# A change to a kernel

A Trainium2 kernel in raw Bass. Each change is traced through the code before it is run; then its result is given, and at the end why.

## The inputs

The reference program's inputs, by name, type and shape:

~~~text
x: float32 [4, 512, 256]
ctx_1024: float32 [4, 512, 256]
g_xattn: float32 [1]
g_ffn: float32 [1]
L0_ffn_gate_w: float32 [16, 256]
L0_ffn_up_w: float32 [16, 1024, 256]
L0_ffn_up_b: float32 [16, 1024]
L0_ffn_gw: float32 [16, 1024, 256]
L0_ffn_gb: float32 [16, 1024]
L0_ffn_down_w: float32 [16, 256, 1024]
L0_ffn_down_b: float32 [16, 256]
L0_ffn_sh_gate_w: float32 [512, 256]
L0_ffn_sh_up_w: float32 [512, 256]
L0_ffn_sh_down_w: float32 [256, 512]
~~~

## The kernel

This version passes the check below. Parts that the changes do not touch are left out, as marked.

~~~python
import concourse.bass as bass
from concourse import mybir
from contextlib import ExitStack
F32 = mybir.dt.float32
BF16 = mybir.dt.bfloat16
I32 = mybir.dt.int32
F16 = mybir.dt.float16
F32R = mybir.dt.float32r
ALU = mybir.AluOpType
ACT = mybir.ActivationFunctionType
P = 128
B, S, D = 4, 512, 256
# ... lines 13 to 16 left out
W = S // NK
CELL = W + 1
PAD = 32
STEPS = S + NK
HALF = 16
RING = 2 * HALF
CHUNKS = STEPS // RING
# ... lines 24 to 48 left out
def weight_place(wt, q, part):
    if q < 8:
        m, kc, half = q // 4, (q % 4) // 2, q % 2
        return wt[:, part, m, kc * F + half * 512:kc * F + (half + 1) * 512]
    return wt[:, part, 2, (q - 8) * 512:(q - 7) * 512]
# ... lines 54 to 65 left out
def prepare_distances(nc, h):
    ctx = ExitStack()
    with ctx:
        sb = lambda name, shape, dt=F32: ctx.enter_context(nc.sbuf_tensor(name, shape, dt))
        sem = lambda name: ctx.enter_context(nc.semaphore(name))
# ... lines 71 to 85 left out
        bank = [ctx.enter_context(nc.psum_tensor(f"pA{i}", [P, 512], F32)) for i in range(8)]
# ... lines 87 to 149 left out
            nc.vector.memset(h["tiny"][:, :], TINY)
            dve.wait_ge(pidx_ready, 1)
            link(nc.vector.tensor_scalar(out=pidx[:, 1:2], in0=pidx[:, 0:1], scalar1=NK - 1, scalar2=None, op0=ALU.bitwise_and))
            link(nc.vector.tensor_scalar(out=bcol[:, 0:1], in0=pidx[:, 1:2], scalar1=0.0, scalar2=BIG, op0=ALU.is_equal, op1=ALU.mult))
            link(nc.vector.tensor_scalar(out=h["first_block"][:, :], in0=pidx[:, 1:2], scalar1=0.0, scalar2=None, op0=ALU.is_equal))
            link(nc.vector.tensor_scalar(out=h["not_first"][:, :], in0=pidx[:, 1:2], scalar1=0.0, scalar2=None, op0=ALU.not_equal))
            link(nc.vector.tensor_copy(h["block_id"][:, :], pidx[:, 1:2]))
            link(nc.vector.tensor_scalar(out=h["last_block"][:, :], in0=pidx[:, 1:2], scalar1=float(NK - 1), scalar2=None, op0=ALU.is_equal))
            dve.wait_ge(x_in, 16)
            for i in range(NT):
                last = nc.vector.bn_stats(bnst[:, i, :], X[:, i, :])
            link(last)
            for i in range(NT):
                last = nc.vector.bn_aggr(mv[:, i, :], bnst[:, i, :])
            link(last)
            nc.vector.tensor_scalar(out=sd[:, 0, :], in0=mv[:, :, 1], scalar1=EPS, scalar2=None, op0=ALU.add).then_inc(var_ready, 1)
            dve.wait_ge(root_ready, 1)
            dve.wait_ge(var_ready, 1)
            link(nc.vector.reciprocal(sd[:, 2, :], sd[:, 1, :]))
            link(nc.vector.tensor_tensor(out=sd[:, 3, :], in0=sd[:, 0, :], in1=sd[:, 2, :], op=ALU.mult))
            link(nc.vector.tensor_tensor(out=sd[:, 2, :], in0=sd[:, 3, :], in1=sd[:, 1, :], op=ALU.add))
            link(nc.vector.tensor_scalar(out=sd[:, 3, :], in0=sd[:, 2, :], scalar1=0.5, scalar2=None, op0=ALU.mult))
            link(nc.vector.reciprocal(sd[:, 2, :], sd[:, 3, :]))
            for i in range(NT):
                nc.vector.tensor_scalar(out=XN[:, i, :], in0=X[:, i, :], scalar1=mv[:, i, 0:1], scalar2=sd[:, 2, i:i + 1],
                                        op0=ALU.subtract, op1=ALU.mult).then_inc(xn_ready, 1)
            for g in range(KC * B):
                dve.wait_ge(x_T, g + 1)
                nc.vector.tensor_copy(XT[:, g % KC, g // KC, :], bank[4 + g % 4][:, :]).then_inc(x_Te, 1)
            for b in range(B):
                dve.wait_ge(bb_done, b + 1)
                nc.vector.tensor_copy(bbrow[0:1, b, :], bank[b][0:1, :]).then_inc(bb_ready, 1)
            nc.vector.tensor_copy(laid[:, :, 0], bcol[:, 0:1].to_broadcast([P, P]))
            for b in range(B):
                dve.wait_ge(d_done, b + 1)
                nc.vector.tensor_scalar(out=d2[:, b, :], in0=bank[4 + b][:, :], scalar1=aa[:, b * ST:b * ST + 1],
                                        scalar2=TINY, op0=ALU.add, op1=ALU.max).then_inc(d_evac, 1)
            dve.wait_ge(inv_ready, 1)
            dve.wait_ge(d_evac, B)
            link(nc.vector.tensor_tensor(out=XSQ[:, 0, :, :], in0=root, in1=root, op=ALU.mult))
            link(nc.vector.tensor_tensor(out=XSQ[:, 1, :, :], in0=d2, in1=XSQ[:, 0, :, :], op=ALU.subtract))
            link(nc.vector.tensor_tensor(out=XSQ[:, 0, :, :], in0=XSQ[:, 1, :, :], in1=half_inv, op=ALU.mult))
            nc.vector.tensor_tensor(out=root, in0=root, in1=XSQ[:, 0, :, :], op=ALU.add).then_inc(newton, 1)
            for g in (1, 3):
                dve.wait_ge(w_T, g + 1)
                nc.vector.tensor_copy(laid[:, :, 1 + 4 * g:5 + 4 * g].rearrange("p i w -> p w i"),
                                      bank[g][:, :].rearrange("p (w i) -> p w i", w=4)).then_inc(w_evD, 1)
        @block.tensor
        def _(pe):
            pe.wait_ge(ident_ready, 1)
            pe.wait_ge(c_in, 16)
            for g in range(KC * B):
                if g >= 4:
                    pe.wait_ge(c_Te, g - 3)
                for t in range(ST):
                    last = nc.tensor.transpose(bank[g % 4][:, t * P:(t + 1) * P],
                                               C[:, (g // KC) * ST + t, (g % KC) * P:(g % KC + 1) * P], ident[:, :])
                last.then_inc(c_T, 1)
            for g in range(KC * B):
                pe.wait_ge(xn_ready, (g // KC + 1) * ST)
                if g >= 4:
                    pe.wait_ge(x_Te, g - 3)
                for t in range(ST):
                    last = nc.tensor.transpose(bank[4 + g % 4][:, t * P:(t + 1) * P],
                                               XN[:, (g // KC) * ST + t, (g % KC) * P:(g % KC + 1) * P], ident[:, :])
                last.then_inc(x_T, 1)
            pe.wait_ge(ones_ready, 1)
            pe.wait_ge(c_Te, KC * B)
            for b in range(B):
                pe.wait_ge(sq_ready, KC * (b + 1))
                for kc in range(KC):
                    last = nc.tensor.matmul(bank[b][0:1, :], ones[:, 0:1], XSQ[:, kc, b, :], start=(kc == 0), stop=(kc == KC - 1))
                last.then_inc(bb_done, 1)
            pe.wait_ge(bb_ready, B)
            pe.wait_ge(x_Te, KC * B)
            distance_matmuls(nc, pe, h, bank, 0, d_done, lambda b: None)
            pe.wait_ge(newton, 1)
            distance_transposes(nc, h, bank, w_T)
def accumulate_costs(nc, h):
    ctx = ExitStack()
# ... lines 230 to 236 stand in the diff
        left0 = sb("left0", [P, 1])
        isup = sb("isup", [P, GR, W])
        points = [sb(f"points{i}", [P, W, 2, RING]) for i in range(2)]
        column = [sb(f"column{i}", [P, W, 2, RING]) for i in range(2)]
        leave = [sb(f"leave{i}", [P, W, RING + 1]) for i in range(2)]
        exit_ = sb("exit", [P, W, RING + 1])
        passed = sb("passed", [P, 2, RING])
        dexit_ring = [sb(f"dexit_ring{i}", [P, RING]) for i in range(2)]
        when = sb("when", [P, 2, STEPS])
        when0 = sb("when0", [P, 2, STEPS])
        tch, set_up = sem("tchB"), sem("set_upB")
        dist_in = [sem(f"dist_in{i}") for i in range(2)]
        rows_ready = [sem(f"rows_ready{i}") for i in range(2)]
        points_ready, first_ready, column_ready = sem("points_ready"), sem("first_ready"), sem("column_ready")
        leave_ready, leave_kept, exit_ready, exit_kept = sem("leave_ready"), sem("leave_kept"), sem("exit_ready"), sem("exit_kept")
        dleave, dexit, steps = h["dleave"], h["dexit"], h["steps"]
        d2, root, half_inv, laid, residual = h["d2"], h["root"], h["half_inv"], h["laid"], h["residual"]
        bank = [ctx.enter_context(nc.psum_tensor(f"pB{i}", [P, 512], F32)) for i in range(8)]
        d_done, d_evac, root_ready, newton, w_T, w_ev, d_out, log_ready = [sem(n) for n in (
            "d_doneB", "d_evacB", "root_readyB", "newtonB", "w_TB", "w_evB", "d_outB", "log_readyB")]
        nch = sem("nchB")
        PER = CHUNKS // ST
        dd = h["dd"]
        skew = bass.AP(dd.tensor, dd.offset, [[NK * DROWS * CELL, B], [(DROWS - 1) * CELL, NK], [1, DROWS * CELL]])
        block = ctx.enter_context(nc.Block())
        @block.sync
        def _(sp):
            def load(c):
                for hf in range(2):
                    sp.wait_ge(rows_ready[hf], c + 1)
                    sp.dma_start(dist[hf][:, :], skew[:, :, bass.ds((c * RING + (PAD + hf * HALF)) * CELL, HALF * CELL)])\
                        .then_inc(dist_in[hf], 16)
            sp.sem_inc(d_out, 16)
            with sp.Fori(0, ST) as it:
                sp.wait_ge(d_out, it * 16 + 16)
                for i in range(PER):
                    load(it * PER + i)
            load(CHUNKS - 1)
# ... lines 275 to 294 stand in the diff
                    nc.vector.tensor_tensor(out=dexit_ring[c_par][:, :], in0=exit_[:, W - 1, 1:RING + 1], in1=exit_[:, W - 1, 0:RING], op=ALU.subtract)
                    nc.vector.tensor_copy(exit_[:, 0:W - 1, 0], exit_[:, 0:W - 1, RING])
                elif x == 2:
                    dve.wait_ge(first_ready, c + 1)
                    col = column[1 - c_par]
                    nc.vector.tensor_tensor_scan(out=exit_[:, 0, 1:RING + 1], data0=col[:, 0, 0, :], data1=col[:, 0, 1, :],
                                                 initial=exit_[:, 0, 0:1], op0=ALU.max, op1=ALU.max)
                elif x == 5:
                    nc.vector.tensor_copy(exit_[:, W - 1:W, 0], exit_[:, W - 1:W, RING])
                elif w >= 1 and part == 0:
                    src = exit_[:, w - 1, 1:RING + 1]
                    nc.vector.tensor_tensor(out=passed[:, :, :], in0=pt[:, w, :, :],
                                            in1=bass.AP(src.tensor, src.offset, [list(src.ap[0]), [-1, 2], [1, RING]]), op=ALU.mult)
# ... lines 308 to 332 stand in the diff
                for u in range(RING):
                    hf = u // HALF
                    cur, prev = rows[:, u + 1, :], rows[:, u if u else RING, :]
# ... lines 336 to 346 stand in the diff
                    if u % HALF == 0:
                        dve.wait_ge(dist_in[hf], c * 16 + 16)
                    dve.wait_ge(tch, 2 * u + 1)
                    nc.vector.tensor_tensor_scan(out=cur, data0=upper[:, u, :], data1=dist[hf][:, (u % HALF) * CELL:(u % HALF + 1) * CELL],
                                                 initial=left0[:, :], op0=ALU.min, op1=ALU.add).then_inc(tch, 1)
                    aside(c, c_par, 2 * u + 1)
                    dve.wait_ge(tch, 2 * u + 2)
            nc.vector.memset(rows[:, :, :], BIG)
            for i in range(2):
                nc.vector.memset(points[i][:, :, :, :], 0.0)
                nc.vector.memset(leave[i][:, :, :], 0.0)
            nc.vector.memset(exit_[:, :, :], 0.0)
            nc.vector.memset(upper[:, :, :], BIG).then_inc(tch, 1)
            dve.wait_ge(tch, 1)
            nc.vector.tensor_scalar(out=rows[:, RING, 0:1], in0=h["first_block"][:, :], scalar1=-BIG, scalar2=BIG,
                                    op0=ALU.mult, op1=ALU.add).then_inc(tch, 1)
            dve.wait_ge(tch, 2)
            dve.wait_ge(set_up, 3)
            dve.sem_inc(rows_ready[0], 1)
            with dve.Fori(0, CHUNKS // 2) as n:
                for c_par in range(2):
                    chunk(n * 2 + c_par, c_par)
# ... lines 369 to 392 stand in the diff
            for n, it in enumerate(range(1, ST)):
                distance_matmuls(nc, pe, h, bank, it, d_done, lambda b: pe.wait_ge(d_evac, B * (n - 1) + b + 1) if n else None)
                pe.wait_ge(newton, n + 1)
                if n:
                    pe.wait_ge(w_ev, B * n)
                distance_transposes(nc, h, bank, w_T)
        @block.scalar
        def _(act):
            for n, it in enumerate(range(1, ST)):
                for b in range(B):
                    act.wait_ge(d_done, B * n + b + 1)
                    nc.scalar.activation(d2[:, b, :], bank[4 + b][:, :], ACT.Relu, bias=h["aa"][:, b * ST + it:b * ST + it + 1]).then_inc(d_evac, 1)
                act.wait_ge(d_evac, B * (n + 1))
                nc.scalar.activation(half_inv, d2, ACT.Ln, bias=h["tiny"][:, :]).then_inc(log_ready, 1)
                act.wait_ge(log_ready, n + 1)
                nc.scalar.activation(half_inv, half_inv, ACT.Exp, scale=-0.5, bias=h["lnhalf"][:, :])
                nc.scalar.activation(root, d2, ACT.Sqrt).then_inc(root_ready, 1)
                act.wait_ge(d_out, 16 * (n + 1))
                for g in range(4):
                    act.wait_ge(w_T, 4 * n + g + 1)
                    nc.scalar.activation(laid[:, :, 1 + 4 * g:5 + 4 * g].rearrange("p i w -> p w i"),
                                         bank[g][:, :].rearrange("p (w i) -> p w i", w=4), ACT.Copy).then_inc(w_ev, 1)
                act.wait_ge(w_ev, 4 * (n + 1))
                act.dma_start(dd[:, PAD + it * P:PAD + (it + 1) * P, :], laid).then_inc(d_out, 16)
        @block.gpsimd
        def _(pool):
            nc.gpsimd.iota(steps[:, :], pattern=[[1, STEPS]], base=0, channel_multiplier=0,
                           allow_small_or_imprecise_dtypes=True).then_inc(set_up, 1)
            for i in range(2):
                nc.gpsimd.memset(column[i][:, :, :, :], 0.0).then_inc(set_up, 1)
            pool.wait_ge(set_up, 3)
            nc.gpsimd.tensor_scalar(out=when[:, 0, :], in0=steps[:, :], scalar1=0.0, scalar2=None, op0=ALU.add).then_inc(set_up, 1)
            nc.gpsimd.tensor_scalar(out=when[:, 1, :], in0=steps[:, :], scalar1=-0.75, scalar2=None, op0=ALU.add).then_inc(set_up, 1)
            pool.wait_ge(set_up, 5)
            nc.gpsimd.tensor_scalar(out=when0[:, :, :], in0=when[:, :, :], scalar1=h["not_first"][:, :], scalar2=None, op0=ALU.mult).then_inc(set_up, 1)
            pool.wait_ge(set_up, 6)
            pool.sem_inc(first_ready, 1)
            pool.sem_inc(column_ready, 1)
            pool.sem_inc(leave_kept, 2)
            pool.sem_inc(exit_kept, 3)
            def entries(c, c_par):
                pool.wait_ge(points_ready, c + 2)
                at = lambda tab: tab[:, :, bass.ds(c * RING, RING)]
                nc.gpsimd.tensor_tensor(out=column[c_par][:, 0, :, :], in0=points[c_par][:, 0, :, :], in1=at(when0), op=ALU.mult).then_inc(first_ready, 1)
                nc.gpsimd.tensor_tensor(out=column[c_par][:, 1:W, :, :], in0=points[c_par][:, 1:W, :, :],
                                        in1=at(when).unsqueeze(1).to_broadcast([P, W - 1, 2, RING]), op=ALU.mult).then_inc(column_ready, 1)
            def keep(c, c_par):
                pool.wait_ge(exit_ready, c + 3)
                nc.gpsimd.tensor_copy(dexit[:, bass.ds(c * RING + RING, RING)], dexit_ring[c_par][:, :]).then_inc(exit_kept, 1)
                pool.wait_ge(leave_ready, c + 3)
                nc.gpsimd.tensor_tensor(out=dleave[:, :, bass.ds(c * RING + RING, RING)], in0=leave[c_par][:, :, 1:RING + 1],
                                        in1=leave[c_par][:, :, 0:RING], op=ALU.subtract).then_inc(leave_kept, 1)
            def refine(tile, b):
                pool.wait_ge(root_ready, tile)
                r, done = root[:, b, :], 4 * b
                if b:
                    pool.wait_ge(nch, done)
                nc.gpsimd.tensor_tensor(out=residual, in0=r, in1=r, op=ALU.mult).then_inc(nch, 1)
                pool.wait_ge(nch, done + 1)
                nc.gpsimd.tensor_tensor(out=residual, in0=d2[:, b, :], in1=residual, op=ALU.subtract).then_inc(nch, 1)
                pool.wait_ge(nch, done + 2)
                nc.gpsimd.tensor_tensor(out=residual, in0=residual, in1=half_inv[:, b, :], op=ALU.mult).then_inc(nch, 1)
                pool.wait_ge(nch, done + 3)
                nc.gpsimd.tensor_tensor(out=r, in0=r, in1=residual, op=ALU.add).then_inc(nch, 1)
                if b == B - 1:
                    pool.wait_ge(nch, 4 * B)
                    pool.sem_inc(newton, 1)
            def tile_chunks(n, next_tile):
                if next_tile:
                    pool.sem_clear(nch)
                for i in range(PER):
                    c = n * PER + i
                    entries(c, i % 2)
                    keep(c - 1, 1 - i % 2)
                    if next_tile and i < 2:
                        refine(n + 1, 2 * i)
                        refine(n + 1, 2 * i + 1)
            with pool.Fori(0, ST - 1) as n:
                tile_chunks(n, True)
            tile_chunks(ST - 1, False)
            entries(CHUNKS - 1, 0)
            keep(CHUNKS - 2, 1)
            keep(CHUNKS - 1, 0)
def trace_path(nc, h):
    ctx = ExitStack()
    with ctx:
        sb = lambda name, shape, dt=F32: ctx.enter_context(nc.sbuf_tensor(name, shape, dt))
        sem = lambda name: ctx.enter_context(nc.semaphore(name))
# ... lines 481 to 491 left out
        tch, span_ready, span_out, c_high = sem("tchC"), sem("span_ready"), sem("span_out"), sem("c_high")
        wn = sb("wnC", [P, WSIZE])
        full = sb("full", [P, 2, 512])
        bank = [ctx.enter_context(nc.psum_tensor(f"pC{i}", [P, 512], F32)) for i in range(2)]
# ... lines 496 to 498 left out
        def _(dve):
            n = [0]
            def link(ins):
                n[0] += 1
                ins.then_inc(tch, 1)
                dve.wait_ge(tch, n[0])
# ... lines 505 to 509 left out
            look(found[:, 0:1], step1[:, :], entry[:, :], dexit[:, RING:])
            link(nc.vector.tensor_scalar(out=dexit[:, :], in0=dexit[:, :], scalar1=not_last[:, :], scalar2=None, op0=ALU.mult))
            link(nc.vector.scalar_tensor_tensor(out=dexit[:, RING:RING + 1], in0=found[:, 0:1], scalar=last[:, :], in1=dexit[:, RING:RING + 1], op0=ALU.mult, op1=ALU.add))
            from_right = [min(k + 1, NK - 1) for k in range(NK)]
            with dve.Fori(0, NK // AT_ONCE) as _:
                dve.sem_clear(tch)
                for i in range(AT_ONCE):
                    nc.vector.stream_shuffle(entry[:, :], found[:, 0:1], from_right).then_inc(tch, 1)
                    dve.wait_ge(tch, 2 * i + 1)
                    nc.vector.scalar_tensor_tensor(out=junk[:, :], in0=step1[:, :], scalar=entry[:, :], in1=dexit[:, RING:], op0=ALU.is_le,
                                                   op1=ALU.mult, accum_out=found[:, 0:1]).then_inc(tch, 1)
                    dve.wait_ge(tch, 2 * i + 2)
            dve.sem_clear(tch)
# ... lines 523 to 526 left out
            for w in reversed(range(W)):
                look(at[:, w:w + 1], steps[:, :], at[:, w + 1:w + 2], dleave[:, w, RING:])
# ... lines 529 to 571 left out
def align(nc, h):
    ctx = ExitStack()
    with ctx:
        sb = lambda name, shape, dt=F32: ctx.enter_context(nc.sbuf_tensor(name, shape, dt))
        sem = lambda name: ctx.enter_context(nc.semaphore(name))
# ... lines 577 to 623 left out
        def _(pe):
            for n in range(2 * B):
                b, jp = n // 2, n % 2
                for j in range(2):
                    jt = 2 * jp + j
                    for it in range(ST):
                        if n == 0 and j == 0:
                            pe.wait_ge(path_ready, it + 1)
                        for part in range(2):
                            last = nc.tensor.matmul(acc[n][:, j * D:(j + 1) * D], path[:, it, b * S + jt * P:b * S + (jt + 1) * P],
                                                    parts[:, part, b * ST + it, :], start=(it == 0 and part == 0), stop=(it == ST - 1 and part == 1))
                last.then_inc(sums, 1)
def route(nc, h):
    ctx = ExitStack()
    with ctx:
        sb = lambda name, shape, dt=F32: ctx.enter_context(nc.sbuf_tensor(name, shape, dt))
        sem = lambda name: ctx.enter_context(nc.semaphore(name))
# ... lines 641 to 679 left out
        bank = [ctx.enter_context(nc.psum_tensor(f"pR{i}", [P, 512], F32)) for i in range(8)]
# ... lines 681 to 758 left out
        def _(dve):
# ... lines 760 to 841 left out
            nc.vector.tensor_tensor_scan(out=gtc[:, :], data0=gt[:, :], data1=zero[:, :], initial=0.0, op0=ALU.add, op1=ALU.add)
            link(nc.vector.tensor_tensor_scan(out=eqc[:, :], data0=eq[:, :], data1=zero[:, :], initial=0.0, op0=ALU.add, op1=ALU.add))
# ... lines 844 to 866 left out
            for g in range(2):
                eb = lambda ap: ap.rearrange("p (e b) -> p e b", e=8)
                part = lambda v: bank[2 + g][:, v * P:(v + 1) * P].rearrange("p (b e) -> p e b", e=8)
                link(nc.vector.tensor_copy(eb(idv[:, 0, :]), part(1)))
                link(nc.vector.scalar_tensor_tensor(out=eb(idv[:, 1, :]), in0=part(0), scalar=float(P), in1=eb(idv[:, 0, :]),
# ... lines 872 to 974 left out
def run_experts(nc, h):
    ctx = ExitStack()
    with ctx:
        sb = lambda name, shape, dt=F32: ctx.enter_context(nc.sbuf_tensor(name, shape, dt))
        sem = lambda name: ctx.enter_context(nc.semaphore(name))
# ... lines 980 to 1071 left out
        def target(q, k, part):
            return weight_place(wt[k], q, part) if q < WG else xgT[k][:, part, :, :].rearrange("p a b -> p (a b)")
# ... lines 1074 to 1195 left out
def build(nc, x, ctx_rows, g_xattn, g_ffn, gate_w, up_w, up_b, gw, gb, down_w, down_b, sh_gate_w, sh_up_w, sh_down_w, out):
# ... lines 1197 to 1203 left out
    with ctx:
# ... lines 1205 to 1216 left out
        with ExitStack() as attend:
            h["C"] = left(attend, "C", [P, NT, D])
            with ExitStack() as walk:
                h["dleave"] = left(walk, "dleave", [P, W, RING + STEPS])
                h["dexit"] = left(walk, "dexit", [P, RING + STEPS])
# ... lines 1222 to 1257 left out
~~~

## The check

Each version is built for the chip and then run in the instruction-level simulator with its race detector on. The run must end, and the outputs must be finite and agree with the reference within bounds. A version can fail by a data race, a semaphore race, a deadlock, NaN or inf, wrong values, a read of memory that it has not written, or a refusal by the build. The simulator fills memory that was never written with NaN and refuses most reads of bytes that still belong to an earlier tile. The race detector takes semaphore waits and drains, with what follows from them, as order. Queue order serves between TensorE's matmuls and transposes, except in the row-tile case below; on another engine it does not order a compute instruction's write after an earlier compute instruction's read, whatever the distance. It also counts as data races, when nothing orders them, two engines on one PSUM bank and 32-partition quadrant, reads included; two matmuls from different row tiles of one tiling mode into one bank and quadrant; and two Pool instructions in which different Q7 cores both read or both write the same 16 partitions, the cores being counted from each operand's start partition. A wait on an engine's compute instruction covers its earlier compute instructions. Most reads of SBUF or PSUM bytes last written under another tensor's name are refused, padding included.

## Change 1, to the kernel above

~~~diff
--- before.py
+++ after.py
@@ -230,7 +230,8 @@
     with ctx:
         sb = lambda name, shape, dt=F32: ctx.enter_context(nc.sbuf_tensor(name, shape, dt))
         sem = lambda name: ctx.enter_context(nc.semaphore(name))
-        GR = 4
+        GR = 8
+        EXIT0, LEAVE0 = 14, 25
         dist = [sb(f"dist{i}", [P, HALF * CELL]) for i in range(2)]
         rows = sb("rowsB", [P, RING + 1, CELL])
         upper = sb("upper", [P, RING, CELL])
@@ -275,20 +276,21 @@
         @block.vector
         def _(dve):
             def mark(c_par, slot):
-                g, part = (slot // 8 - 1) % (RING // GR), slot % 8
+                g, part = (slot // 16 - 1) % (RING // GR), slot % 16
                 lo = g * GR
-                pt = points[1 - c_par if slot < 8 else c_par]
+                pt = points[1 - c_par if slot < 16 else c_par]
                 diag, up, left = rows[:, lo:lo + GR, 0:W], rows[:, lo:lo + GR, 1:CELL], rows[:, lo + 1:lo + 1 + GR, 0:W]
                 out = lambda s: pt[:, :, s, lo:lo + GR].rearrange("p w t -> p t w")
-                if part == 0:
+                if part == 3:
                     nc.vector.tensor_tensor(out=isup[:, :, :], in0=up, in1=diag, op=ALU.is_lt)
-                if part == 1:
+                if part == 7:
                     nc.vector.tensor_tensor(out=out(0), in0=left, in1=upper[:, lo:lo + GR, 1:CELL], op=ALU.is_lt)
-                if part == 3:
+                if part == 11:
                     nc.vector.scalar_tensor_tensor(out=out(1), in0=isup[:, :, :], scalar=0.5, in1=out(0), op0=ALU.is_lt, op1=ALU.is_gt)
+                return part in (3, 7, 11)
             def leave_block(c, c_par, slot):
-                x = (slot - 8) % 64
-                pt = points[1 - c_par if slot >= 8 else c_par]
+                x = (slot - EXIT0) % 64
+                pt = points[1 - c_par if slot >= EXIT0 else c_par]
                 w, part = x // 4, x % 4
                 if x == 0:
                     dve.wait_ge(exit_kept, c + 1)
@@ -308,25 +310,24 @@
                 elif w >= 1 and part == 2:
                     nc.vector.tensor_tensor_scan(out=exit_[:, w, 1:RING + 1], data0=passed[:, 0, :], data1=passed[:, 1, :],
                                                  initial=exit_[:, w, 0:1], op0=ALU.max, op1=ALU.max)
+                return x % 2 == 0 or x == 5
             def leave_column(c, c_par, slot):
-                x = (slot - 17) % 64
-                new = 1 - c_par if slot >= 17 else c_par
-                if slot == 15:
+                x = (slot - LEAVE0) % 64
+                new = 1 - c_par if slot >= LEAVE0 else c_par
+                if slot == LEAVE0 - 2:
                     dve.wait_ge(leave_kept, c + 1)
                     nc.vector.tensor_copy(leave[1 - c_par][:, :, 0], leave[c_par][:, :, RING])
-                if x % 4:
-                    return
                 if x == 0:
                     dve.wait_ge(column_ready, c + 1)
-                w = x // 4
-                nc.vector.tensor_tensor_scan(out=leave[new][:, w, 1:RING + 1], data0=column[new][:, w, 0, :], data1=column[new][:, w, 1, :],
-                                             initial=leave[new][:, w, 0:1], op0=ALU.max, op1=ALU.max)
+                if x % 4 == 0:
+                    w = x // 4
+                    nc.vector.tensor_tensor_scan(out=leave[new][:, w, 1:RING + 1], data0=column[new][:, w, 0, :], data1=column[new][:, w, 1, :],
+                                                 initial=leave[new][:, w, 0:1], op0=ALU.max, op1=ALU.max)
+                return x % 4 == 0 or slot == LEAVE0 - 2
             def aside(c, c_par, slot):
-                mark(c_par, slot)
                 if slot == 5:
                     nc.vector.tensor_copy(rows[:, 0, :], rows[:, RING, :])
-                leave_block(c, c_par, slot)
-                leave_column(c, c_par, slot)
+                return any([mark(c_par, slot), leave_block(c, c_par, slot), leave_column(c, c_par, slot)])
             from_left = [(p - 1) % NK for p in range(NK)]
             def chunk(c, c_par):
                 dve.sem_clear(tch)
@@ -336,11 +337,11 @@
                     shuffle = nc.vector.stream_shuffle(left0[:, :], prev[:, W:CELL], from_left)
                     if u % HALF == 0:
                         shuffle.then_inc(rows_ready[1 - hf], 1)
-                    if u == 3:
+                    if u == 6:
                         shuffle.then_inc(points_ready, 1)
-                    if u == 5:
+                    if u == EXIT0 // 2 + 1:
                         shuffle.then_inc(exit_ready, 1)
-                    if u == 8:
+                    if u == LEAVE0 // 2 - 1:
                         shuffle.then_inc(leave_ready, 1)
                     nc.vector.tensor_tensor(out=upper[:, u, 1:CELL], in0=prev[:, 0:W], in1=prev[:, 1:CELL], op=ALU.min).then_inc(tch, 1)
                     aside(c, c_par, 2 * u)
@@ -369,24 +370,21 @@
             chunk(CHUNKS - 1, 0)
             dve.sem_clear(tch)
             n = 0
-            for c, slots in (CHUNKS, 64), (CHUNKS + 1, 14):
+            for c, slots in (CHUNKS, 64), (CHUNKS + 1, LEAVE0 - 3):
                 for slot in range(slots):
-                    if slot % 2 and slot % 4 == 3 and slot not in (3, 15):
-                        continue
                     if c == CHUNKS:
-                        aside(c, c % 2, slot)
+                        anything = aside(c, c % 2, slot)
                     else:
-                        if slot <= 8:
-                            leave_block(c, c % 2, slot)
-                        leave_column(c, c % 2, slot)
-                    n += 1
-                    nc.vector.tensor_copy(left0[:, :], upper[:, 0, 0:1]).then_inc(tch, 1)
-                    dve.wait_ge(tch, n)
-                    if (c, slot) == (CHUNKS, 4):
+                        anything = any([slot <= EXIT0 and leave_block(c, c % 2, slot), leave_column(c, c % 2, slot)])
+                    if anything:
+                        n += 1
+                        nc.vector.tensor_copy(left0[:, :], upper[:, 0, 0:1]).then_inc(tch, 1)
+                        dve.wait_ge(tch, n)
+                    if (c, slot) == (CHUNKS, 11):
                         dve.sem_inc(points_ready, 1)
-                    if slot == 8:
+                    if slot == EXIT0:
                         dve.sem_inc(exit_ready, 1)
-                    if slot == 13:
+                    if slot == LEAVE0 - 4:
                         dve.sem_inc(leave_ready, 1)
         @block.tensor
         def _(pe):
~~~

### Trace

1. The hunks, in order.
 - Names: `GR` 4 to 8, so `isup` doubles; new `EXIT0, LEAVE0 = 14, 25`.
 - `mark`: group period 8 to 16 slots; parts 0, 1, 3 become 3, 7, 11. Touches `rows`, `upper`, `isup`, `points`.
 - `leave_block`: offset 8 to 14. Touches `exit_`, `passed`, `dexit_ring`, `exit_kept`, `first_ready`.
 - `leave_column`: offset 17 to 25, boundary copy at slot 23. Touches `leave`, `column`, `leave_kept`, `column_ready`.
 - `aside`: returns a flag.
 - `chunk`: `points_ready` at u=6, `exit_ready` at u=8, `leave_ready` at u=11.
 - Tail: waits only when something was issued; second pass has 22 slots.

2. Sizes. The 64-slot period with `w = x // 4` gives W=16, and `W = S // NK` gives NK=32. So STEPS=544, RING=32, CHUNKS=17, CELL=17. `isup` grows from 256 to 512 bytes per partition, small. The operands of `mark` are all [P, 8, 16].

3. Slot distance. In step u the order is shuffle, `upper` (tick 2u+1), aside(2u), wait 2u+1, scan (tick 2u+2), aside(2u+1), wait 2u+2. Work of aside(2u) is covered by the wait at 2u+2, and work of aside(2u+1) by the wait on tick 2u+3. Results are therefore ordered two slots later, not one. The Trainium skill says the Vector DRAIN does not make a same-engine read-after-write safe, so the distance must be at least 2.

4. Does `mark` read finished rows? Slot 19: g=0, lo=0, rows 0..7. Row 0 was copied at slot 5 and row 8 is written at u=7, waited at tick 16. Slot 35: g=1, rows 8..16, the last written at u=15. Slot 51: g=2, rows 16..24, the last at u=23, tick 48. Slots 3, 7, 11 of the next chunk take g=3, rows 24..32 and `upper` 24..31, rewritten only from u=23 on. The gaps 3 to 7 to 11 are four slots. This closes.

5. Does Pool see finished points, and does DVE overwrite them too early? `entries(c)` waits `points_ready` at c+2, raised by the u=6 shuffle of chunk c+1, after slot 11's write. The same buffer is rewritten at slot 23 of chunk c+2. `dve.wait_ge(column_ready, c + 1)` at slot 25 of chunk c+1 has already waited for entries(c). DVE's own last `pt` read of the old points is x=60, slot 10. Ordered.

6. `leave_column`. x=60 falls on slot (25+60)-64=21; the slot 23 copy reads `leave[c_par][:, :, RING]` two slots later; slot 25 starts the scans two slots after that. `leave_ready` rides the u=11 shuffle, after slot 21. In chunk 0, slots 1 to 21 give x=40..60 at every fourth slot, reading `column[0]`. Pool memsets it and `dve.wait_ge(set_up, 3)` covers it; `leave` is memset too. No unwritten read here.

7. `leave_block` over a steady chunk. Slot 14 is x=0, slot 16 the w=0 scan, slot 18 writes `passed` for w=1, slot 20 scans it. The run continues over the chunk border: slot 62 is x=48, w=12, part 0, writing `passed`. Slot 0 of the next chunk is x=50, w=12, part 2, scanning `passed`. Slot 12 is x=62, the w=15 scan, and slot 14 then reads `exit_[:, W - 1]`. Between chunks the gaps are two slots and the order holds.

8. What of chunk 0, where no slot 62 came before? `aside(0, 0, 0)` calls `leave_block(0, 0, 0)`: x = (0-14) % 64 = 50, w = 12, part = 2. The branches x==0, x==2, x==5 and part 0 all miss, and this one is taken: `tensor_tensor_scan(out=exit_[:, w, 1:RING + 1], data0=passed[:, 0, :], data1=passed[:, 1, :]`. Who wrote `passed`? The vector start memsets `rows`, `points`, `leave`, `exit_` and `upper`. The Pool start memsets `column` only. ScalarE, PE and SP never touch it. Its only writer is the part 0 multiply, first reached at slot 2 (x=52, w=13).

9. Was the same slot safe with offset 8? Slot 0 then gave x=56, w=14, part 0, which writes `passed`, and slot 2 gave x=58, part 2, which reads it. The border fell between pairs, so no initial value was needed. Offset 14 cuts the pair in half. The block's printed code is complete here, so no omitted line of it can fill the buffer, and an earlier phase's bytes would carry another tensor's name.

10. Semaphore totals. `keep(16)` waits `exit_ready` and `leave_ready` at 19: 17 chunks plus tail slots 14 and 21, each met in both tail passes (the second runs 0..21). `entries(16)` waits `points_ready` at 18: 17 plus tail slot 11. Tail slot 16 waits `first_ready` 18 and slot 25 `column_ready` 18; both come from `entries(16)`, already released at slot 11. The second pass's slot 14 waits `exit_kept` 19, given by 3 plus keep(-1..14), and keep(14) needs `exit_ready` 17. No cycle.

11. Tail waits. Every slot that issues part of the chain returns true and is followed by a counted copy and wait. Slot 5's `rows` copy returns nothing of its own, and slot 5 is x=55 for `leave_block` and x=44 for `leave_column`, which returns true. Covered.

12. Weighing. Ordering, counts and bounds of the shifted schedule close. The first aside of the first chunk certainly reads `passed` before any write, on every schedule and ahead of every other shifted access. If the bytes were fresh they would be NaN, but the read itself comes first. The forecast is a refused read of unwritten memory.

Verdict before the run: it reads memory that it has not written, or goes out of bounds (chance of passing: 4 in 100).

### Result

The version read memory that it had not written, or went out of bounds.

~~~text
RuntimeError: Attempt to read data for sbuf tensor passed (id: 53) accessed memory that's potentially conflicting with
  - XSQ (line 69, 
~~~

## Trying a fix

Step 8 found this fault: the refused tensor `passed` (id 53) is the scan input at slot 0. The overlapping `XSQ` (line 69) is the earlier tensor whose bytes remain there; the message is cut after it. The repair here supplies initial zeros, ordered before chunk 0.

~~~diff
--- before.py
+++ after.py
@@ -358,4 +358,5 @@
                 nc.vector.memset(leave[i][:, :, :], 0.0)
             nc.vector.memset(exit_[:, :, :], 0.0)
+            nc.vector.memset(passed[:, :, :], 0.0)
             nc.vector.memset(upper[:, :, :], BIG).then_inc(tch, 1)
             dve.wait_ge(tch, 1)
~~~

The new memset precedes the counted `upper` memset, so `dve.wait_ge(tch, 1)` covers it before the first scan. Zeros under two max operations leave the zeroed `exit_` at zero, as the empty history before chunk 0 requires. No count or allocation changes. The remaining risk is a second fault that the early refusal hid, in the tail or at a chunk border; retracing the gaps and totals finds none. Chance of passing: 91 in 100.

The patched version passed the check.

The patched version passed; it was not run on a chip. The run confirms that `passed` is initialised before its first scan and that no second fault was hidden behind the refusal. The patch cures the fault: the scan now takes zeros in place of leftover bytes. The offset 14 and every other part of the change stay, at the price of one set-up memset on the vector engine, outside the loop.

## Why change 1 failed

The deciding rule is the check's: most reads of SBUF or PSUM bytes last written under another tensor's name are refused, and the scan's read of `passed` is one of them. Before the change the write/scan pairs of every chunk began at slot 0, so chunk 0 wrote `passed` before scanning it. That alignment, and no initial value, protected the scan.

On a chip (not run) the scan would take stale bytes into `exit_[:, 12, 1:RING + 1]` by `max`. A positive value would be carried on through `exit_[:, 0:W - 1, 0]`. Whether the stale values are large enough to change a result is not settled by the printed code.

The trace in hindsight. The forecast was right, and step 8 decided it. Step 9 rightly named the contrast with offset 8 and foresaw bytes under another tensor's name. Step 12 left fresh NaN bytes as an alternative, which the message excludes. The recount of slots 19, 35 and 51, of the totals 18 and 19 and of the 22-slot second pass agrees. The failing run stopped in chunk 0, so it did not test steps 10 and 11 on the tail. The patched version keeps `EXIT0` at 14 and ran that tail to the end, which bears both steps out.

To carry over. When a software-pipelined schedule is shifted by a constant, evaluate its modular slot formula at the first slot of the first chunk. Check that no write/read pair through a scratch buffer that is never initialised is cut there, with the read first.
